# A change to a kernel

A Trainium2 kernel in Tile. Each change is traced through the code before it is run; then its result is given, and at the end why.

## The inputs

From the reference program:

~~~python
kernel_name = 'mk_conv_seq_d4_conv_nchw128_f8d26d'
~~~

The reference program's inputs, by name, type and shape:

~~~text
x: float32 [2, 128, 64, 64]
L0_conv_gn_w: float32 [128]
L0_conv_gn_b: float32 [128]
L0_conv_w_qkv: float32 [384, 128]
L0_conv_b_qkv: float32 [384]
L0_conv_w_proj: float32 [128, 128]
L0_conv_b_proj: float32 [128]
L1_conv_cv1_w: float32 [64, 128, 3, 3]
L1_conv_cv1_g: float32 [64]
L1_conv_cv1_b: float32 [64]
L1_conv_conv0_w: float32 [128, 64, 9, 9]
L1_conv_conv0_g: float32 [128]
L1_conv_conv0_b: float32 [128]
L1_conv_offx_w: float32 [18, 64, 3, 3]
L1_conv_offx_b: float32 [18]
L1_conv_offx_g: float32 [18]
L1_conv_offx_beta: float32 [18]
L1_conv_dscx_w: float32 [128, 64, 9]
L1_conv_dscx_b: float32 [128]
L1_conv_gnx_g: float32 [128]
L1_conv_gnx_b: float32 [128]
L1_conv_offy_w: float32 [18, 64, 3, 3]
L1_conv_offy_b: float32 [18]
L1_conv_offy_g: float32 [18]
L1_conv_offy_beta: float32 [18]
L1_conv_dscy_w: float32 [128, 64, 9]
L1_conv_dscy_b: float32 [128]
L1_conv_gny_g: float32 [128]
L1_conv_gny_b: float32 [128]
L1_conv_fuse_w: float32 [128, 384, 1, 1]
L1_conv_fuse_g: float32 [128]
L1_conv_fuse_b: float32 [128]
L2_conv_w1: float32 [128, 128, 3, 3]
L2_conv_b1: float32 [128]
L2_conv_w2: float32 [128, 128, 3, 3]
L2_conv_b2: float32 [128]
L3_conv_ln_w: float32 [128]
L3_conv_ln_b: float32 [128]
L3_conv_W_in: float32 [512, 128]
L3_conv_conv_w: float32 [256, 1, 4]
L3_conv_conv_b: float32 [256]
L3_conv_W_xp: float32 [40, 256]
L3_conv_W_dt: float32 [256, 8]
L3_conv_b_dt: float32 [256]
L3_conv_A_log: float32 [256, 16]
L3_conv_Dp: float32 [256]
L3_conv_W_out: float32 [128, 256]
L3_conv_W_fuse: float32 [128, 512]
L3_conv_b_fuse: float32 [128]
~~~

## The kernel

This version passes the check below. Parts that the changes do not touch are left out, as marked.

~~~python
from contextlib import ExitStack
import numpy as np
import concourse.bass as bass
import concourse.tile as tile
from concourse import mybir
from concourse.masks import make_identity
from concourse._compat import with_exitstack
F32 = mybir.dt.float32
F16 = mybir.dt.float16
BF16 = mybir.dt.bfloat16
F32R = mybir.dt.float32r
I32 = mybir.dt.int32
AF = mybir.ActivationFunctionType
ALU = mybir.AluOpType
AX = mybir.AxisListType
PSUM = bass.MemoryType.PSUM
P = 128
NB = 2
HW = 64
L = HW * HW
BLK = 512
NBLK = L // BLK
RB = BLK // HW
NH = 4
CH = P // NH
K9 = 9
KC = K9 // 2
HP = HW + 2
H8 = HW + 2 * KC
N_STATE = 16
DTR = 8
VEC = [
# ... lines 33 to 39 left out
VI = {n: i for i, n in enumerate(VEC)}
class Ctx:
    pass
def interior(g, b, r0=0, rows=HW):
    return g.xa[:, b, 1 + r0 : 1 + r0 + rows, 1 : 1 + HW]
def columns(g, b, w0, n):
    return g.xa[:, b, 1 : 1 + HW, 1 + w0 : 1 + w0 + n].rearrange("p h w -> p w h")
def img(t):
    return t.rearrange("p (r w) -> p r w", w=HW)
def vec(g, name):
    i = VI[name]
    return g.vecs[:, i : i + 1]
def group_affine(g, sm, ps_tile, mv, grp, gamma, beta, eps, unbias):
    nc = g.nc
    nc.tensor.matmul(ps_tile[:, 0:1], grp, mv[:, 0:1], start=True, stop=True)
    mg = sm.tile([P, 1], F32, name="ga_mg")
    nc.vector.tensor_copy(mg, ps_tile[:, 0:1])
    dm = sm.tile([P, 1], F32, name="ga_dm")
    nc.vector.tensor_sub(dm, mv[:, 0:1], mg)
    vt = sm.tile([P, 1], F32, name="ga_vt")
    nc.vector.scalar_tensor_tensor(vt, dm, dm, mv[:, 1:2], ALU.mult, ALU.add)
    nc.tensor.matmul(ps_tile[:, 1:2], grp, vt, start=True, stop=True)
    sd = sm.tile([P, 1], F32, name="ga_sd")
    nc.scalar.activation(sd, ps_tile[:, 1:2], AF.Sqrt, bias=eps, scale=unbias)
    rs = sm.tile([P, 1], F32, name="ga_rs")
    nc.vector.reciprocal(rs, sd)
    sc = sm.tile([P, 1], F32, name="ga_sc")
    nc.vector.tensor_mul(sc, rs, gamma)
    tm = sm.tile([P, 1], F32, name="ga_tm")
    nc.vector.tensor_mul(tm, mg, sc)
    sh = sm.tile([P, 1], F32, name="ga_sh")
    nc.vector.tensor_sub(sh, beta, tm)
    return sc, sh
def flat(ap):
    return ap.rearrange("p r w -> p (r w)")
def layer0(g, I):
    nc, tc = g.nc, g.tc
    with ExitStack() as ctx:
        w = ctx.enter_context(tc.tile_pool(name="l0w", bufs=1))
        dr = ctx.enter_context(tc.tile_pool(name="l0dr", bufs=1, space=bass.MemoryType.DRAM))
        wv = w.tile([P, P], F32, name="wv")
        nc.scalar.dma_start(wv, I["wvT"])
        bv = w.tile([P, P], F32, name="bv")
        nc.scalar.dma_start(bv, I["bv"].partition_broadcast(P))
        wp3 = w.tile([96, NH, P], F32, name="wp3")
        nc.scalar.dma_start(wp3, I["wproj3"])
        flag = w.tile([1, 1], I32, name="flag")
        qd = [dr.tile([P, L], F32, name=f"qd{b}") for b in range(NB)]
        kd = [dr.tile([P, L], F32, name=f"kd{b}") for b in range(NB)]
        with ExitStack() as pctx:
            pw = pctx.enter_context(tc.tile_pool(name="l0pw", bufs=1))
            sm = pctx.enter_context(tc.tile_pool(name="l0psm", bufs=2))
            cp = pctx.enter_context(tc.tile_pool(name="l0cp", bufs=3))
            psq = pctx.enter_context(tc.tile_pool(name="l0psq", bufs=3, space=PSUM))
            psg = pctx.enter_context(tc.tile_pool(name="l0psg", bufs=2, space=PSUM))
            wqk = pw.tile([P, 4, P], F32, name="wqk")
            nc.scalar.dma_start(wqk, I["wqkT"])
            grp = pw.tile([P, P], F32, name="grp")
            nc.scalar.dma_start(grp, I["grp_mod"])
            hsel = pw.tile([P, NH], F32, name="hsel")
            nc.scalar.dma_start(hsel, I["hsel"])
            top = pw.tile([P, NB, 2, NBLK], F32, name="top")
            for b in range(NB):
                st = sm.tile([P, NBLK, 6], F32, name="st")
                for k in range(NBLK):
                    nc.vector.bn_stats(st[:, k, :], interior(g, b, k * RB, RB).rearrange("p r w -> p r w"))
                mv = sm.tile([P, 2], F32, name="mv")
                nc.vector.bn_aggr(mv, st.rearrange("p k s -> p (k s)"))
                pg = psg.tile([P, BLK], F32, name="pm")
# ... lines 109 to 113 left out
                for k in range(NBLK):
                    cols = slice(k * BLK, (k + 1) * BLK)
                    xv = interior(g, b, k * RB, RB)
                    cs = cp.tile([P, 2, BLK], F32, name="cs")
                    nc.sync.dma_start(cs, I["cossin"][:, :, cols])
                    for j, (n1, dst) in enumerate((("bq", qd[b]), ("bk", kd[b]))):
                        pq = psq.tile([P, 2, BLK], F32, name="pq")
                        for i in range(2):
                            nc.tensor.matmul(pq[:, i, :], wqk[:, 2 * j + i, :], xv, start=True, stop=True)
                        t1 = sm.tile([P, BLK], F32, name="rt1")
                        nc.vector.scalar_tensor_tensor(t1, pq[:, 0, :], vec(g, n1), cs[:, 0, :], ALU.add, ALU.mult)
                        t2 = sm.tile([P, BLK], F32, name="rt2")
                        nc.vector.scalar_tensor_tensor(t2, pq[:, 1, :], vec(g, n1 + "s"), cs[:, 1, :], ALU.add, ALU.mult)
                        t3 = cp.tile([P, BLK], F32, name="rt3")
# ... lines 128 to 130 left out
            t4 = pw.tile([P, NB, 2], F32, name="t4")
            nc.vector.tensor_reduce(t4, top, AX.X, ALU.max)
            nc.vector.tensor_mul(t4, t4, t4)
            pn = psg.tile([P, BLK], F32, name="pm")
# ... lines 135 to 138 left out
            hn = pw.tile([1, NB, 2, NH], F32, name="hn")
            nc.vector.tensor_copy(hn.rearrange("p b j h -> p (b j h)"), pn[0:1, : NB * 2 * NH])
            pr = pw.tile([1, NB, NH], F32, name="pr")
            nc.vector.tensor_mul(pr, hn[:, :, 0, :], hn[:, :, 1, :])
            ok = pw.tile([1, NB, NH], F32, name="ok")
            nc.vector.tensor_scalar(ok, pr, 81.0, None, ALU.is_lt)
            okm = pw.tile([1, 1], F32, name="okm")
# ... lines 146 to 152 left out
def project_v(g, b, wv, bv, v3, sm, ps_tile):
    nc = g.nc
    nc.gpsimd.memset(v3[:, :, :, 3 * CH :], 1.0)
    for k in range(NBLK):
        xf = sm.tile([P, BLK], F32, name="xf")
# ... lines 158 to 163 left out
        v32 = sm.tile([P, 4, NH, CH], F32, name="v32")
# ... lines 165 to 171 left out
        nc.vector.tensor_copy(dst[:, :, :, 0:CH], v32)
        nc.gpsimd.tensor_sub(v32, v32, dst[:, :, :, 0:CH])
        nc.vector.tensor_copy(dst[:, :, :, CH : 2 * CH], v32)
        nc.gpsimd.tensor_sub(dst[:, :, :, 2 * CH : 3 * CH], v32, dst[:, :, :, CH : 2 * CH])
def attend(g, wv, bv, wp3, qd, kd):
    nc, tc = g.nc, g.tc
    NS = L // P
    GR = 2
    with ExitStack() as ctx:
        kp = ctx.enter_context(tc.tile_pool(name="l0kp", bufs=2))
        qp = ctx.enter_context(tc.tile_pool(name="l0qp", bufs=2))
        vp = ctx.enter_context(tc.tile_pool(name="l0vp", bufs=2))
        sm = ctx.enter_context(tc.tile_pool(name="l0asm", bufs=2))
        ep = ctx.enter_context(tc.tile_pool(name="l0ep", bufs=8))
        pss = ctx.enter_context(tc.tile_pool(name="l0pss", bufs=3, space=PSUM))
        psa = ctx.enter_context(tc.tile_pool(name="l0psa", bufs=2, space=PSUM))
        k4, v3, q4 = {}, {}, {}
        def load_k(b):
            k4[b] = kp.tile([P, NH, NS // 4, P], F32, name="k4")
            for h in range(NH):
                src = kd[b][h * CH : (h + 1) * CH, :].rearrange("p (j r m) -> p j r m", r=4, m=P)
                for r in range(4):
                    nc.sync.dma_start(k4[b][r * CH : (r + 1) * CH, h], src[:, :, r, :])
        def load_q(b, h):
            q4[b, h] = qp.tile([P, L], F32, name="q4")
            for r in range(4):
                nc.sync.dma_start(q4[b, h][r * CH : (r + 1) * CH, :], qd[b][h * CH : (h + 1) * CH, :])
        def load_v(b):
            v3[b] = vp.tile([P, NS, NH, P], BF16, name="v3")
            project_v(g, b, wv, bv, v3[b], sm, lambda: pss.tile([P, GR, BLK], F32, name="ps")[:, 0, :])
        def scores(group):
            ps = pss.tile([P, GR, BLK], F32, name="ps")
            for i, (b, h, qb, kb) in enumerate(group):
                rows = slice((kb % 4) * CH, (kb % 4 + 1) * CH)
                nc.tensor.matmul(
                    ps[:, i, :], k4[b][rows, h, kb // 4, :], q4[b, h][rows, qb * BLK : (qb + 1) * BLK],
                    start=True, stop=True,
                )
            e = ep.tile([P, GR, BLK], F16, name="e16")
            n = len(group)
            nc.scalar.activation(e[:, :n, :], ps[:, :n, :], AF.Exp)
            return e
        acc = None
        def weigh(group, e):
            nonlocal acc
            for i, (b, h, qb, kb) in enumerate(group):
                if kb == 0:
                    acc = psa.tile([P, BLK], F32, name="acc")
                nc.tensor.matmul(acc, v3[b][:, kb, h, :], e[:, i, :], start=(kb == 0), stop=(kb == NS - 1))
                if kb == NS - 1:
                    done.append((b, h, qb, normalise(acc)))
        def normalise(acc):
            rec = sm.tile([96, BLK], F32, name="rec")
            nc.vector.reciprocal(rec[0:32], acc[96:128])
            nc.vector.tensor_copy(rec[32:64], rec[0:32])
            nc.vector.tensor_copy(rec[64:96], rec[0:32])
            an = sm.tile([96, BLK], F32, name="an")
            nc.vector.tensor_tensor(an, acc[0:96], rec, ALU.mult)
            return an
        def project(b, h, qb, an):
            pp = pss.tile([P, GR, BLK], F32, name="ps")
            nc.tensor.matmul(pp[:, 0, :], wp3[:, h, :], an, start=True, stop=True)
            xv = interior(g, b, qb * RB, RB)
            if h == 0:
                nc.vector.scalar_tensor_tensor(xv, img(pp[:, 0, :]), vec(g, "b_proj"), xv, ALU.add, ALU.add)
            else:
                nc.vector.tensor_add(xv, xv, img(pp[:, 0, :]))
        units = [
            (b, h, qb, kb) for b in range(NB) for h in range(NH) for qb in range(NBLK) for kb in range(NS)
        ]
        load_k(0)
# ... lines 243 to 267 left out
def attend_any(g, wv, bv, wp3, qd, kd):
    nc, tc = g.nc, g.tc
    NS = L // P
    with ExitStack() as ctx:
        big = ctx.enter_context(tc.tile_pool(name="l0big", bufs=1))
        sm = ctx.enter_context(tc.tile_pool(name="l0sm", bufs=2))
        at = ctx.enter_context(tc.tile_pool(name="l0at", bufs=2))
        pss = ctx.enter_context(tc.tile_pool(name="l0ps2", bufs=2, space=PSUM))
        pst = ctx.enter_context(tc.tile_pool(name="l0pst", bufs=2, space=PSUM))
        pso = ctx.enter_context(tc.tile_pool(name="l0pso", bufs=1, space=PSUM))
        id16 = big.tile([P, P], F16, name="id16")
        nc.vector.tensor_copy(id16, g.ident)
        for b in range(NB):
            qr = big.tile([P, L], F32, name="qr")
            kr = big.tile([P, L], F32, name="kr")
            nc.sync.dma_start(qr, qd[b])
            nc.sync.dma_start(kr, kd[b])
            v3 = big.tile([P, NS, NH, P], BF16, name="v3s")
            project_v(g, b, wv, bv, v3, sm, lambda: pss.tile([P, 2, BLK], F32, name="ps")[:, 0, :])
            def scores(qt, h):
                rows = slice(h * CH, (h + 1) * CH)
                s16 = at.tile([P, L], F16, name="s16")
                mx = sm.tile([P, 4], F32, name="mx")
                for j in range(4):
                    ps = pss.tile([P, 2, BLK], F32, name="ps")
                    for i in range(2):
                        k0 = (2 * j + i) * BLK
                        nc.tensor.matmul(
                            ps[:, i, :],
                            qr[rows, qt * P : (qt + 1) * P],
                            kr[rows, k0 : k0 + BLK],
                            start=True,
                            stop=True,
                        )
                    nc.vector.tensor_scalar(
                        s16[:, j * 2 * BLK : (j + 1) * 2 * BLK],
                        ps.rearrange("p a b -> p (a b)"),
                        1.0, None, ALU.mult, ALU.max, accum_out=mx[:, j : j + 1],
                    )
                nm16 = sm.tile([P, 1], F16, name="nm16")
                with nc.allow_low_precision("the reference's softmax is in float16"):
                    nc.vector.tensor_reduce(nm16, mx, AX.X, ALU.max, negate=True)
                nm = sm.tile([P, 1], F32, name="nm")
                nc.vector.tensor_scalar(nm, nm16, 8.0, None, ALU.add)
                e16 = at.tile([P, L], F16, name="e16s")
                return s16, nm, e16
            for qt in range(NS):
                aT = sm.tile([96, NH, P], F32, name="aT")
                for h in range(NH):
                    s16, nm, e16 = scores(qt, h)
                    nc.scalar.activation(e16, s16, AF.Exp, bias=nm)
                    pt = at.tile([P, NS, P], F16, name="pt")
                    for j in range(4):
                        pp = pst.tile([P, 8, P], F16, name="pp")
# ... lines 322 to 325 left out
                    po = pso.tile([P, P], F32, name="po")
                    for s in range(NS):
                        nc.tensor.matmul(po, v3[:, s, h, :], pt[:, s, :], start=(s == 0), stop=(s == NS - 1))
                    rec = sm.tile([96, P], F32, name="recs")
                    for j in range(3):
                        nc.vector.reciprocal(rec[32 * j : 32 * j + 32], po[96:128])
                    nc.vector.tensor_tensor(aT[:, h, :], po[0:96], rec, ALU.mult)
                pp = pso.tile([P, P], F32, name="pm")
                for h in range(NH):
                    nc.tensor.matmul(pp, wp3[:, h, :], aT[:, h, :], start=(h == 0), stop=(h == NH - 1))
                xv = interior(g, b, qt * 2, 2)
                nc.vector.scalar_tensor_tensor(xv, img(pp), vec(g, "b_proj"), xv, ALU.add, ALU.add)
def layer1(g, I):
    nc, tc = g.nc, g.tc
    with ExitStack() as ctx:
        big = ctx.enter_context(tc.tile_pool(name="l1big", bufs=1))
        sm = ctx.enter_context(tc.tile_pool(name="l1sm", bufs=2))
        hr = big.tile([P, H8, H8], F32, name="hr")
        fu = big.tile([P, NB, L], F32, name="fu")
        cum = big.tile([50, L], F32, name="cum")
        dsw = big.tile([P, 2, K9, P], F32, name="dsw")
        for b in range(NB):
            nc.scalar.dma_start(dsw[64 * b : 64 * b + 64], I["dscT"])
        grp = big.tile([P, P], F32, name="grp1")
        nc.scalar.dma_start(grp, I["grp_div"])
        fw = big.tile([P, 3, P], F32, name="fw")
        nc.scalar.dma_start(fw, I["fuseT"])
        with ExitStack() as actx:
            a = actx.enter_context(tc.tile_pool(name="l1a", bufs=1))
            ps = actx.enter_context(tc.tile_pool(name="l1ps", bufs=2, space=PSUM))
            cw = a.tile([P, 9, 64], F32, name="cw")
            nc.sync.dma_start(cw, I["cv1T"])
            w0 = a.tile([P, 81, P], F32, name="w0")
# ... lines 359 to 361 left out
            ow = a.tile([P, 9, 50], F32, name="ow")
            nc.scalar.dma_start(ow, I["offT"])
            ov = a.tile([50, 3], F32, name="ov")
            nc.scalar.dma_start(ov, I["offv"])
            cmat = a.tile([50, 50], F32, name="cmat")
            nc.scalar.dma_start(cmat, I["cum"])
            ob = a.tile([50, 1], F32, name="ob")
            nc.vector.scalar_tensor_tensor(ob, ov[:, 0:1], ov[:, 1:2], ov[:, 2:3], ALU.mult, ALU.add)
            hz = a.tile([P, H8, H8], F32, name="hz")
            nc.gpsimd.memset(hz, 0.0)
            for k in range(NBLK):
                r0 = k * RB
                pc = ps.tile([P, BLK], F32, name="pc")
                for b in range(NB):
                    for t in range(9):
                        dy, dx = divmod(t, 3)
                        nc.tensor.matmul(
                            pc[64 * b : 64 * b + 64, :],
                            cw[:, t, :],
                            g.xa[:, b, r0 + dy : r0 + dy + RB, dx : dx + HW],
                            start=(t == 0),
                            stop=(t == 8),
                        )
                nc.scalar.activation(
                    hz[:, KC + r0 : KC + r0 + RB, KC : KC + HW], img(pc), AF.Gelu,
                    bias=vec(g, "cv1_b"), scale=vec(g, "cv1_g"),
                )
            lo, hi = KC, KC + HW
            nc.gpsimd.tensor_copy(hr[:, lo:hi, lo:hi], hz[:, lo:hi, lo:hi])
            nc.gpsimd.tensor_copy(hr[:, 0:lo, lo:hi], hz[:, lo : lo + 1, lo:hi].to_broadcast([P, KC, HW]))
            nc.gpsimd.tensor_copy(hr[:, hi:, lo:hi], hz[:, hi - 1 : hi, lo:hi].to_broadcast([P, KC, HW]))
            nc.gpsimd.tensor_copy(hr[:, :, 0:lo], hr[:, :, lo : lo + 1].to_broadcast([P, H8, KC]))
            nc.gpsimd.tensor_copy(hr[:, :, hi:], hr[:, :, hi - 1 : hi].to_broadcast([P, H8, KC]))
            for k in range(NBLK):
                r0 = k * RB
                pc = ps.tile([P, BLK], F32, name="pc")
                for t in range(9):
                    dy, dx = divmod(t, 3)
                    y0, x0 = r0 + KC - 1 + dy, KC - 1 + dx
                    nc.tensor.matmul(
                        pc[:50, :], ow[:, t, :], hz[:, y0 : y0 + RB, x0 : x0 + HW],
                        start=(t == 0), stop=(t == 8),
                    )
                th = sm.tile([50, BLK], F32, name="th")
                nc.scalar.activation(th, pc[:50, :], AF.Tanh, bias=ob, scale=ov[:, 0:1])
                pu = ps.tile([P, BLK], F32, name="pc")
                nc.tensor.matmul(pu[:50, :], cmat, th, start=True, stop=True)
                nc.vector.tensor_copy(cum[:, k * BLK : (k + 1) * BLK], pu[:50, :])
            for k in range(NBLK):
                r0 = k * RB
                acc = [ps.tile([P, BLK], F32, name=f"acc{b}") for b in range(NB)]
                for t in range(81):
                    dy, dx = divmod(t, 9)
                    for b in range(NB):
                        rows = slice(64 * b, 64 * b + 64)
                        nc.tensor.matmul(
                            acc[b], w0[rows, t, :], hz[rows, r0 + dy : r0 + dy + RB, dx : dx + HW],
                            start=(t == 0), stop=(t == 80),
                        )
                for b in range(NB):
                    o = sm.tile([P, BLK], F32, name="osil")
                    nc.scalar.activation(o, acc[b], AF.Silu, bias=vec(g, "conv0_b"), scale=vec(g, "conv0_g"))
                    pf = ps.tile([P, BLK], F32, name="pf")
                    nc.tensor.matmul(pf, fw[:, 0, :], o, start=True, stop=True)
                    nc.vector.tensor_copy(fu[:, b, k * BLK : (k + 1) * BLK], pf)
        with ExitStack() as bctx:
            bp = bctx.enter_context(tc.tile_pool(name="l1b", bufs=1))
            wk = bctx.enter_context(tc.tile_pool(name="l1wk", bufs=4))
            ps = bctx.enter_context(tc.tile_pool(name="l1ps2", bufs=2, space=PSUM))
            sel = bp.tile([50, K9, NB, 64], F32, name="sel")
# ... lines 432 to 438 left out
            dvec = bp.tile([P, K9], F32, name="dvec")
# ... lines 440 to 442 left out
            for di, nm in enumerate(("x", "y")):
                rows = slice(32 * di, 32 * di + 2 * K9)
                oraw = bp.tile([P, NB, L], F32, name="oraw")
                st = sm.tile([P, NB, NBLK, 6], F32, name="st1")
                for k in range(NBLK):
                    r0 = k * RB
                    cols = slice(k * BLK, (k + 1) * BLK)
                    hats = {}
                    for d in sorted(range(-KC, KC + 1), key=lambda d: -abs(d)):
                        hat = bp.tile([50, BLK], F32, name=f"hat{d + KC}")
                        nc.scalar.activation(hat[rows], cum[rows, cols], AF.Abs, bias=dvec[rows, d + KC : d + KC + 1])
                        nc.scalar.activation(hat[rows], hat[rows], AF.Relu, bias=g.one[rows], scale=-1.0)
                        hats[d] = hat
                    acc = [ps.tile([P, BLK], F32, name=f"acd{b}") for b in range(NB)]
                    order = sorted(range(K9), key=lambda t: -abs(t - KC))
                    for t in order:
                        kk = t - KC
                        feat = None
                        for d in range(-abs(kk), abs(kk) + 1):
                            dy, dx = (d, kk) if di == 0 else (kk, d)
                            hv = hr[:, r0 + KC + dy : r0 + KC + dy + RB, KC + dx : KC + dx + HW]
                            if kk == 0:
                                feat = hv
                                break
                            bc = ps.tile([P, BLK], F32, name="bc")
                            nc.tensor.matmul(
                                bc, sel[rows, t].rearrange("p b c -> p (b c)"), hats[d][rows],
                                start=True, stop=True,
                            )
                            if feat is None:
                                feat = wk.tile([P, RB, HW], F32, name="feat")
                                nc.vector.tensor_tensor(feat, img(bc), hv, ALU.mult)
                            else:
                                pd = wk.tile([P, RB, HW], F32, name="pd")
                                nc.vector.tensor_tensor(pd, img(bc), hv, ALU.mult)
                                eng = nc.vector if n_add % 3 == 2 else nc.gpsimd
                                n_add += 1
                                eng.tensor_add(feat, feat, pd)
# ... lines 481 to 486 left out
                    for b in range(NB):
                        nc.scalar.activation(oraw[:, b, cols], acc[b], AF.Identity, bias=vec(g, f"dsc{nm}_b"))
                        nc.vector.bn_stats(st[:, b, k, :], oraw[:, b, cols])
                for b in range(NB):
                    mv = sm.tile([P, 2], F32, name="mv1")
                    nc.vector.bn_aggr(mv, st[:, b].rearrange("p k s -> p (k s)"))
                    pg = ps.tile([P, BLK], F32, name="pf")
                    sc, sh = group_affine(g, sm, pg, mv, grp, vec(g, f"gn{nm}_g"), vec(g, f"gn{nm}_b"), g.eps5, 1.0)
                    for k in range(NBLK):
                        cols = slice(k * BLK, (k + 1) * BLK)
                        o = sm.tile([P, BLK], F32, name="osil2")
                        nc.scalar.activation(o, oraw[:, b, cols], AF.Silu, bias=sh, scale=sc)
                        pf = ps.tile([P, BLK], F32, name="pf")
                        nc.tensor.matmul(pf, fw[:, 1 + di, :], o, start=True, stop=True)
                        nc.vector.tensor_add(fu[:, b, cols], fu[:, b, cols], pf)
            for b in range(NB):
                for k in range(2):
                    cols = slice(k * L // 2, (k + 1) * L // 2)
                    nc.scalar.activation(fu[:, b, cols], fu[:, b, cols], AF.Silu, bias=vec(g, "fuse_b"), scale=vec(g, "fuse_g"))
            for b in range(NB):
                st = sm.tile([P, NBLK, 6], F32, name="st2")
                for k in range(NBLK):
                    nc.vector.bn_stats(st[:, k, :], fu[:, b, k * BLK : (k + 1) * BLK])
                mv = sm.tile([P, 2], F32, name="mv2")
                nc.vector.bn_aggr(mv, st.rearrange("p k s -> p (k s)"))
                nmean = sm.tile([P, 1], F32, name="nmean")
                nc.vector.tensor_scalar(nmean, mv[:, 0:1], -1.0, None, ALU.mult)
                den = sm.tile([P, 1], F32, name="den")
                nc.vector.tensor_scalar(den, mv[:, 1:2], 4.0 * L / (L - 1.0), 4.0e-4, ALU.mult, ALU.add)
                inv = sm.tile([P, 1], F32, name="inv")
                nc.vector.reciprocal(inv, den)
                for k in range(NBLK // 2):
                    cols = slice(k * 2 * BLK, (k + 1) * 2 * BLK)
                    e = sm.tile([P, 2 * BLK], F32, name="gate")
                    nc.scalar.activation(e, fu[:, b, cols], AF.Square, bias=nmean)
                    nc.scalar.activation(e, e, AF.Sigmoid, bias=g.half, scale=inv)
                    nc.vector.tensor_mul(e, e, fu[:, b, cols])
                    xv = interior(g, b, k * 2 * RB, 2 * RB)
                    nc.gpsimd.tensor_add(xv, xv, img(e))
def layer2(g, I):
    nc, tc = g.nc, g.tc
    with ExitStack() as ctx:
        a = ctx.enter_context(tc.tile_pool(name="l2a", bufs=1))
        ps = ctx.enter_context(tc.tile_pool(name="l2ps", bufs=4, space=PSUM))
        ws = []
        for n in (1, 2):
            wt = a.tile([P, 9, P], F32, name=f"w{n}")
            nc.sync.dma_start(wt, I[f"w{n}T"])
            ws.append(wt)
        b23 = a.tile([P, 1], F32, name="b23")
        nc.vector.tensor_scalar(b23, vec(g, "b2"), 1.0 / 3.0, None, ALU.mult)
        ta = a.tile([P, NB, HP, HP], F32, name="ta")
        nc.gpsimd.memset(ta, 0.0)
        for step in range(3):
            for j, (src, wt) in enumerate(((g.xa, ws[0]), (ta, ws[1]))):
                for b in range(NB):
                    for k in range(NBLK):
                        r0 = k * RB
                        pc = ps.tile([P, BLK], F32, name="pc2")
                        for t in range(9):
                            dy, dx = divmod(t, 3)
                            nc.tensor.matmul(
                                pc, wt[:, t, :], src[:, b, r0 + dy : r0 + dy + RB, dx : dx + HW],
                                start=(t == 0), stop=(t == 8),
                            )
                        if j == 0:
                            nc.scalar.activation(
                                ta[:, b, 1 + r0 : 1 + r0 + RB, 1 : 1 + HW], img(pc), AF.Relu, bias=vec(g, "b1")
                            )
                        else:
                            xv = interior(g, b, r0, RB)
                            nc.vector.scalar_tensor_tensor(xv, img(pc), 1.0 / 3.0, xv, ALU.mult, ALU.add)
                            nc.scalar.activation(xv, xv, AF.Relu if step == 2 else AF.Identity, bias=b23)
def layer3(g, I, out):
    nc, tc = g.nc, g.tc
    NJ = 4
    NNG = N_STATE // NJ
    HB = 3
    with ExitStack() as ctx:
        a = ctx.enter_context(tc.tile_pool(name="l3a", bufs=1))
        dr = ctx.enter_context(tc.tile_pool(name="l3dr", bufs=2, space=bass.MemoryType.DRAM))
        psd = ctx.enter_context(tc.tile_pool(name="l3psd", bufs=3, space=PSUM))
        psb = ctx.enter_context(tc.tile_pool(name="l3psb", bufs=2, space=PSUM))
        psy = ctx.enter_context(tc.tile_pool(name="l3psy", bufs=1, space=PSUM))
        psm = ctx.enter_context(tc.tile_pool(name="l3psm", bufs=2, space=PSUM))
        winz = a.tile([P, 2, P], F32, name="winz")
        nc.sync.dma_start(winz, I["winzT"])
        wxp = a.tile([P, 2, 40], F32, name="wxp")
        nc.sync.dma_start(wxp, I["wxpT"])
        wdt = a.tile([40, 2, P], F32, name="wdt")
        nc.sync.dma_start(wdt[32:40], I["wdtT"])
        am = a.tile([P, 2, 4, NNG], F32, name="am")
        nc.sync.dma_start(am, I["alog4"])
        nc.scalar.activation(am, am, AF.Exp)
        nc.vector.tensor_scalar(am, am, -1.0, None, ALU.mult)
        onesm = a.tile([P, P], F32, name="onesm")
        nc.vector.memset(onesm, 1.0 / P)
        mt = a.tile([P, 2, 4, P], F32, name="mt")
        wcs = a.tile([P, 2, 4, P], F32, name="wcs")
        with ExitStack() as sctx:
            st = sctx.enter_context(tc.tile_pool(name="l3st", bufs=1))
            wout = st.tile([P, 2, P], F32, name="wout")
            nc.sync.dma_start(wout, I["wout"])
            wfu = st.tile([P, 4, P], F32, name="wfu")
            nc.sync.dma_start(wfu, I["wfuseT"])
            for hf in range(2):
                pw = psb.tile([P, BLK], F32, name="pbc")
                nc.tensor.matmul(pw, wout[:, hf, :], wfu.rearrange("p d o -> p (d o)"), start=True, stop=True)
                nc.vector.tensor_copy(mt[:, hf].rearrange("p d o -> p (d o)"), pw)
            winx = st.tile([P, 2, P], F32, name="winx")
            nc.sync.dma_start(winx, I["winX"])
            for hf in range(2):
                pw = psb.tile([P, BLK], F32, name="pbc")
                for s in range(4):
                    ws = st.tile([P, P], F32, name="ws", bufs=2)
                    nc.vector.tensor_scalar(ws, winx[:, hf, :], vec(g, f"cw{hf}_{3 - s}"), None, ALU.mult)
                    nc.tensor.transpose(pw[:, s * P : (s + 1) * P], ws, g.ident)
                nc.vector.tensor_copy(wcs[:, hf].rearrange("p s o -> p (s o)"), pw)
        d4 = ctx.enter_context(tc.tile_pool(name="l3d4", bufs=2))
        wk = ctx.enter_context(tc.tile_pool(name="l3wk", bufs=4))
        up = ctx.enter_context(tc.tile_pool(name="l3u", bufs=2))
        ck = ctx.enter_context(tc.tile_pool(name="l3ck", bufs=2))
        sel = a.tile([4 * N_STATE, 2 * NNG, NJ, 32], F32R, name="sel")
        for p0 in (0, 32):
            nc.vector.tensor_copy(
                sel[p0 : p0 + 32].rearrange("p n j c -> p (n j) c"),
                g.ident[p0 : p0 + 32, p0 : p0 + 32].unsqueeze(2).to_broadcast([32, 32, 32]),
            )
        fold = a.tile([P, 32], F32, name="fold")
        for j in range(NJ):
            nc.vector.tensor_copy(fold[32 * j : 32 * j + 32], g.ident[32 * j : 32 * j + 32, 32 * j : 32 * j + 32])
        hl = a.tile([P, 2, NNG, 4, 1], F32, name="hl")
        xns = [a.tile([P, HW + 2 * HB, HW], F32, name=f"xn{b}") for b in range(NB)]
        N = {}
        def ln_mean(b, k):
            N["mean"] = psb.tile([P, BLK], F32, name="pbc")
            nc.tensor.matmul(N["mean"], onesm, interior(g, b, k * RB, RB), start=True, stop=True)
        def ln_square(b, k):
            xc = N["xc"] = ck.tile([P, BLK], F32, name="xc", bufs=1)
            nc.vector.tensor_sub(img(xc), interior(g, b, k * RB, RB), img(N["mean"]))
            N["sq"] = ck.tile([P, BLK], F32, name="sq", bufs=1)
            nc.scalar.activation(N["sq"], xc, AF.Square)
        def ln_var(b, k):
            N["var"] = psb.tile([P, BLK], F32, name="pbc")
            nc.tensor.matmul(N["var"], onesm, N["sq"], start=True, stop=True)
        def ln_scale(b, k):
            nc.scalar.activation(N["sq"], N["var"], AF.Ln, bias=g.eps5)
            nc.scalar.activation(N["sq"], N["sq"], AF.Exp, scale=-0.5)
            nc.gpsimd.tensor_mul(N["xc"], N["xc"], N["sq"])
        def ln_store(b, k):
            xn = xns[b]
            nc.scalar.activation(
                flat(xn[:, HB + k * RB : HB + (k + 1) * RB, :]), N["xc"], AF.Identity, bias=vec(g, "ln_b"), scale=vec(g, "ln_w")
            )
        def columns_halo(b):
            xn = xns[b]
            top, bot = xn[:, 0:HB, :], xn[:, HB + HW :, :]
            nc.gpsimd.tensor_copy(top[:, :, 1:], xn[:, HW : HW + HB, : HW - 1])
            nc.gpsimd.memset(top[:, :, 0:1], 0.0)
            nc.gpsimd.tensor_copy(bot[:, :, : HW - 1], xn[:, HB : 2 * HB, 1:])
            nc.gpsimd.memset(bot[:, :, HW - 1 :], 0.0)
        def rows_halo(b):
            nc.gpsimd.memset(xns[b][:, HB - 1, HW - HB :], 0.0)
            nc.gpsimd.memset(xns[b][:, HB + HW, :HB], 0.0)
        dirs = ((2, True, False), (3, True, True), (0, False, False), (1, False, True))
        blocks = [
            (b, nd, c)
            for b in range(NB)
            for nd in range(4)
            for c in (range(NBLK - 1, -1, -1) if dirs[nd][2] else range(NBLK))
        ]
        NBK = len(blocks)
        S = {}
        def window(blk, shift):
            b, nd, c = blk
            xn = xns[b]
            if dirs[nd][1]:
                r0 = HB - shift
                return xn[:, r0 : r0 + HW, c * RB : (c + 1) * RB].rearrange("p h w -> p w h")
            f0 = HB * HW + c * BLK - shift
            return flat(xn)[:, f0 : f0 + BLK]
        def shaped(blk, t):
            return img(t) if dirs[blk[1]][1] else t
        def conv(i, hf):
            blk = blocks[i]
            sgn = -1 if dirs[blk[1]][2] else 1
            pu = S[i]["pu", hf] = psm.tile([P, BLK], F32, name="pm3")
            for s in range(4):
                nc.tensor.matmul(shaped(blk, pu), wcs[:, hf, s, :], window(blk, sgn * s), start=(s == 0), stop=(s == 3))
        def conv_silu(i):
            u = S[i]["u"] = up.tile([P, 2, BLK], F32, name="u")
            for hf in range(2):
                nc.scalar.activation(u[:, hf, :], S[i].pop(("pu", hf)), AF.Silu, bias=vec(g, f"cb_{hf}"))
            nc.scalar.preload_act_table_set("natural_log_exp_and_others")
        def zproj(i):
            S[i]["pz"] = []
            for hf in range(2):
                pz = psm.tile([P, BLK], F32, name="pm3")
                nc.tensor.matmul(shaped(blocks[i], pz), winz[:, hf, :], window(blocks[i], 0), start=True, stop=True)
                S[i]["pz"].append(pz)
        def zproj_silu(i):
            z = S[i]["z"] = up.tile([P, 2, BLK], F32, name="z", bufs=1)
            for hf, pz in enumerate(S[i].pop("pz")):
                nc.scalar.activation(z[:, hf, :], pz, AF.Silu)
            nc.scalar.preload_act_table_set("natural_log_exp_and_others")
        def xproj(i):
            S[i]["px"] = px = psm.tile([P, BLK], F32, name="pm3")
            for hf in range(2):
                nc.tensor.matmul(px[:40, :], wxp[:, hf, :], S[i]["u"][:, hf, :], start=(hf == 0), stop=(hf == 1))
        def xproj_copy(i):
            px = S[i].pop("px")
            S[i]["xd"] = ck.tile([40, BLK], F32, name="xd", bufs=1)
            nc.scalar.copy(S[i]["xd"][32:40], px[32:40, :])
            bc = S[i]["bc"] = ck.tile([4 * N_STATE, BLK], F32R, name="bc")
            nc.scalar.copy(bc[0:32], px[0:32, :])
            nc.vector.tensor_sub(bc[32:64], px[0:32, :], bc[0:32].bitcast(F32))
        def delta(i):
            S[i]["pdt"] = []
            for hf in range(2):
                pdt = psm.tile([P, BLK], F32, name="pm3")
                nc.tensor.matmul(pdt, wdt[32:40, hf, :], S[i]["xd"][32:40], start=True, stop=True)
                S[i]["pdt"].append(pdt)
        def softplus(i, hf):
            pdt = S[i]["pdt"][hf]
            dd = ck.tile([P, 2, BLK], F32, name="dd")
            e = ck.tile([P, BLK], F32, name="e")
            nc.scalar.activation(e, pdt, AF.Abs, bias=vec(g, f"bdt_{hf}"))
            nc.scalar.activation(dd[:, 0, :], pdt, AF.Relu, bias=vec(g, f"bdt_{hf}"))
            nc.scalar.activation(e, e, AF.Exp, scale=-1.0)
            nc.scalar.activation(e, e, AF.Ln, bias=g.one)
            S[i]["dd", hf] = dd, e
        def spread(i, hf):
            s_ = S[i]
            dd, e = s_.pop(("dd", hf))
            nc.gpsimd.tensor_add(dd[:, 0, :], dd[:, 0, :], e)
            nc.gpsimd.tensor_mul(dd[:, 1, :], dd[:, 0, :], s_["u"][:, hf, :])
            dx = dr.tile([P, 2, BLK], F32, name="dx")
            nc.sync.dma_start(dx, dd)
            dd4 = d4.tile([P, 2, 4, BLK], F32, name="dd4")
# ... lines 726 to 730 left out
        def weights(k):
            i, hf, ng = groups[k]
            s_ = S[i]
            pb = psb.tile([P, BLK], F32, name="pbc")
            nc.tensor.matmul(pb, sel[:, ng].rearrange("p j c -> p (j c)"), s_["bc"], start=True, stop=True)
            if hf == 0:
                pc = psb.tile([P, BLK], F32, name="pbc")
                nc.tensor.matmul(pc, sel[:, NNG + ng].rearrange("p j c -> p (j c)"), s_["bc"], start=True, stop=True)
                s_["pb", ng], s_["pc", ng] = pb, pc
            G[k] = {"pb": pb, "db": wk.tile([P, 4, BLK], F32, name="db")}
        def copies(k, n):
            i, hf, ng = groups[k]
            if hf == 0:
                t = ck.tile([P, BLK], F32, name=f"{n}4_{ng}", bufs=1)
                nc.scalar.copy(t, S[i].pop(("p" + n, ng)))
                S[i][n, ng] = t
        def db_dve(k):
            i, hf, ng = groups[k]
            x, n = G[k], 3
            nc.vector.tensor_tensor(
                x["db"][:, :n, :], x["pb"].unsqueeze(1).to_broadcast([P, n, BLK]), S[i]["d4", hf][:, 1, :n, :], ALU.mult
            )
        def db_pool(k):
            i, hf, ng = groups[k]
            x, n = G[k], 3
            nc.gpsimd.tensor_tensor(
                x["db"][:, n:, :], S[i]["b", ng].unsqueeze(1).to_broadcast([P, 4 - n, BLK]), S[i]["d4", hf][:, 1, n:, :], ALU.mult
            )
        def expo(k, q):
            i, hf, ng = groups[k]
            da = psd.tile([P, BLK], F32, name="da")
            nc.scalar.activation(da, S[i]["d4", hf][:, 0, q, :], AF.Exp, scale=am[:, hf, q, ng : ng + 1])
            G[k]["da", q] = da
        def scan(k, q):
            i, hf, ng = groups[k]
            d0, d1 = G[k].pop(("da", q)), G[k]["db"][:, q, :]
            if dirs[blocks[i][1]][2]:
                d0, d1 = d0[:, ::-1], d1[:, ::-1]
            first = i % NBLK == 0
            nc.vector.tensor_tensor_scan(d1, d0, d1, 0.0 if first else hl[:, hf, ng, q, :], ALU.mult, ALU.add)
        def keep(k):
            i, hf, ng = groups[k]
            last = 0 if dirs[blocks[i][1]][2] else BLK - 1
            nc.scalar.copy(hl[:, hf, ng], G[k]["db"][:, :, last : last + 1])
        def cmul(k):
            i, hf, ng = groups[k]
            for h in range(2):
                v = G[k]["db"][:, 2 * h : 2 * h + 2, :]
                nc.gpsimd.tensor_mul(v, v, S[i]["c", ng].unsqueeze(1).to_broadcast([P, 2, BLK]))
        def sums(k):
            i, hf, ng = groups[k]
            if ng == 0:
                S[i]["y", hf] = psy.tile([P, BLK], F32, name="py")
            for q in range(4):
                nc.tensor.matmul(
                    S[i]["y", hf][32 * q : 32 * q + 32, :], fold, G[k]["db"][:, q, :],
                    start=(ng == 0), stop=(ng == NNG - 1),
                )
            del G[k]
        def gate(i, hf):
            s_ = S[i]
            gt = s_["gt", hf] = ck.tile([P, BLK], F32, name="gt")
            nc.vector.scalar_tensor_tensor(
                gt, s_["u"][:, hf, :], vec(g, f"dp_{hf}"), s_.pop(("y", hf)), ALU.mult, ALU.add
            )
        def gate_z(i, hf):
            gt = S[i]["gt", hf]
            nc.gpsimd.tensor_mul(gt, gt, S[i]["z"][:, hf, :])
        def finish(i):
            b, nd, c = blocks[i]
            s_ = S.pop(i)
            pf = psm.tile([P, BLK], F32, name="pm3")
            for hf in range(2):
                nc.tensor.matmul(pf, mt[:, hf, dirs[nd][0], :], s_["gt", hf], start=(hf == 0), stop=(hf == 1))
            xv = columns(g, b, c * RB, RB) if dirs[nd][1] else interior(g, b, c * RB, RB)
            if nd == 0:
                nc.vector.scalar_tensor_tensor(xv, img(pf), vec(g, "b_fuse"), xv, ALU.add, ALU.add)
            elif nd < 3:
                nc.vector.tensor_add(xv, xv, img(pf))
            else:
                res = ck.tile([P, BLK], F32, name="res", bufs=1)
                nc.vector.tensor_add(img(res), xv, img(pf))
                nc.sync.dma_start(out[b, :, c * BLK : (c + 1) * BLK], res)
        groups = [(i, hf, ng) for i in range(NBK) for hf in range(2) for ng in range(NNG)]
        G = {}
        def begin(i):
            if i < NBK:
                S[i] = {}
                if i % (4 * NBLK) == 0:
                    columns_halo(blocks[i][0])
                if i % (4 * NBLK) == 2 * NBLK:
                    rows_halo(blocks[i][0])
                conv(i, 0)
        def front(i, slot):
            if i < NBK:
                if slot == 0:
                    conv(i, 1)
                elif slot == 1:
                    conv_silu(i)
                    xproj(i)
                elif slot == 2:
                    xproj_copy(i)
                    delta(i)
                elif slot == 3:
                    softplus(i, 0)
                elif slot == 4:
                    spread(i, 0)
                    softplus(i, 1)
                elif slot == 5:
                    spread(i, 1)
            if 0 < i <= NBK and slot == 5:
                zproj(i - 1)
            if 0 < i <= NBK and slot == 6:
                zproj_silu(i - 1)
            if slot == 7:
                begin(i + 1)
        LN = {4: ln_mean, 5: ln_square, 6: ln_var, 7: ln_scale, 8: ln_store}
        def next_norm(i, slot):
            for j, s in ((i, slot), (i - 1, slot + 8)):
                b, k = divmod(j, 4 * NBLK)
                k -= 4 * NBLK - 2 - NBLK
                if j >= 0 and b + 1 < NB and 0 <= k < NBLK and s in LN:
                    LN[s](b + 1, k)
        with tc.manual_schedule():
            nc.scalar.preload_act_table_set("natural_log_exp_and_others")
            for k in range(NBLK):
                for s in LN.values():
                    s(0, k)
            begin(0)
            for slot in range(8):
                front(0, slot)
            weights(0)
            copies(0, "b")
            copies(0, "c")
            db_dve(0)
            db_pool(0)
            units = [(k, q) for k in range(len(groups)) for q in range(4)]
            AHEAD = 2
            for u in range(AHEAD):
                expo(*units[u])
            for k in range(len(groups) + 8):
                i, slot = divmod(k, 8)
                live = k < len(groups)
# ... lines 874 to 906 left out
def body(ctx, tc, I, out, layers=(0, 1, 2, 3), dump=None):
    nc = tc.nc
    g = Ctx()
    g.nc, g.tc = nc, tc
    keep = ctx.enter_context(tc.tile_pool(name="keep", bufs=1))
    g.xa = keep.tile([P, NB, HP, HP], F32, name="xa")
    for b in range(NB):
        nc.sync.dma_start(interior(g, b), I["x"][b].rearrange("c (h w) -> c h w", w=HW))
    for e in (0, HP - 1):
        nc.gpsimd.memset(g.xa[:, :, e, :], 0.0)
        nc.gpsimd.memset(g.xa[:, :, 1 : HP - 1, e], 0.0)
    g.vecs = keep.tile([P, len(VEC)], F32, name="vecs")
    nc.scalar.dma_start(g.vecs, I["vecs"])
    g.ident = keep.tile([P, P], F32, name="ident")
    make_identity(nc, g.ident)
    cst = keep.tile([P, 4], F32, name="cst")
    for i, v in enumerate((1e-6, 1e-5, 1.0, 0.5)):
        nc.vector.memset(cst[:, i : i + 1], v)
    g.eps6, g.eps5, g.one, g.half = (cst[:, i : i + 1] for i in range(4))
    if 0 in layers:
        layer0(g, I)
    if 1 in layers:
        layer1(g, I)
    if 2 in layers:
        layer2(g, I)
    if 3 in layers:
        layer3(g, I, out)
    else:
        for b in range(NB):
            nc.sync.dma_start(out[b].rearrange("c (h w) -> c h w", w=HW), interior(g, b))
def _constants():
    dh = P // 2
    inv_freq = 1.0 / 10000.0 ** (np.arange(0, dh, 2, dtype=np.float32) / dh)
    f = np.arange(HW, dtype=np.float32)[:, None] * inv_freq[None, :]
    fh = np.broadcast_to(f[:, None, :], (HW, HW, P // 4))
    fw = np.broadcast_to(f[None, :, :], (HW, HW, P // 4))
    freqs = np.concatenate([fh, fw], axis=-1).reshape(L, dh)
    scale = 1.0 / np.sqrt(np.sqrt(CH))
    sign = np.tile(np.array([-1.0, 1.0], np.float32), P // 2)[:, None]
    cossin = scale * np.stack(
        [np.repeat(np.cos(freqs), 2, axis=1).T, sign * np.repeat(np.sin(freqs), 2, axis=1).T], axis=1
    )
# ... lines 949 to 960 left out
def _arrays(i):
# ... lines 962 to 969 left out
    cols = {
        "gn_w": l0["gn_w"], "gn_b": l0["gn_b"], "bq": bq, "bqs": swap(bq), "bk": bk, "bks": swap(bk),
        "b_proj": l0["b_proj"], "cv1_g": two(l1["cv1_g"]), "cv1_b": two(l1["cv1_b"]),
        "b1": l2["b1"], "b2": l2["b2"], "ln_w": l3["ln_w"], "ln_b": l3["ln_b"], "b_fuse": l3["b_fuse"],
    }
    for n in ("conv0_g", "conv0_b", "dscx_b", "gnx_g", "gnx_b", "dscy_b", "gny_g", "gny_b", "fuse_g", "fuse_b"):
# ... lines 976 to 1011 left out
def kernel(**inputs):
# ... lines 1013 to 1016 left out
    for name, a in _arrays(inputs).items():
        arrays[f"in_{name}"] = a
        aps[name] = nc.dram_tensor(f"in_{name}", a.shape, mybir.dt.from_np(a.dtype), kind="ExternalInput").ap()
    out = nc.dram_tensor("out_0", (NB, P, L), F32, kind="ExternalOutput").ap()
# ... lines 1021 to 1025 left out
~~~

## The check

Each version is built for the chip and then run in the instruction-level simulator with its race detector on. The run must end, and the outputs must be finite and agree with the reference within bounds. A version can fail by a data race, a semaphore race, a deadlock, NaN or inf, wrong values, a read of memory that it has not written, or a refusal by the build. The simulator fills memory that was never written with NaN and refuses most reads of bytes that still belong to an earlier tile. Tile gives a tile its slot at its first write; tiles of one tag take their slots in the order in which the code first writes them, while other ready work may be reordered; a deadlock over slots is found when the kernel is built.

## Change 1, to the kernel above

~~~diff
--- before.py
+++ after.py
@@ -577,8 +577,6 @@
         nc.sync.dma_start(wdt[32:40], I["wdtT"])
         am = a.tile([P, 2, 4, NNG], F32, name="am")
         nc.sync.dma_start(am, I["alog4"])
-        nc.scalar.activation(am, am, AF.Exp)
-        nc.vector.tensor_scalar(am, am, -1.0, None, ALU.mult)
         onesm = a.tile([P, P], F32, name="onesm")
         nc.vector.memset(onesm, 1.0 / P)
         mt = a.tile([P, 2, 4, P], F32, name="mt")
@@ -619,24 +617,24 @@
         xns = [a.tile([P, HW + 2 * HB, HW], F32, name=f"xn{b}") for b in range(NB)]
         N = {}
         def ln_mean(b, k):
-            N["mean"] = psb.tile([P, BLK], F32, name="pbc")
-            nc.tensor.matmul(N["mean"], onesm, interior(g, b, k * RB, RB), start=True, stop=True)
+            N[k, "mean"] = psb.tile([P, BLK], F32, name="pbc")
+            nc.tensor.matmul(N[k, "mean"], onesm, interior(g, b, k * RB, RB), start=True, stop=True)
         def ln_square(b, k):
-            xc = N["xc"] = ck.tile([P, BLK], F32, name="xc", bufs=1)
-            nc.vector.tensor_sub(img(xc), interior(g, b, k * RB, RB), img(N["mean"]))
-            N["sq"] = ck.tile([P, BLK], F32, name="sq", bufs=1)
-            nc.scalar.activation(N["sq"], xc, AF.Square)
+            xc = N[k, "xc"] = ck.tile([P, BLK], F32, name="xc")
+            nc.vector.tensor_sub(img(xc), interior(g, b, k * RB, RB), img(N[k, "mean"]))
+            N[k, "sq"] = ck.tile([P, BLK], F32, name="sq")
+            nc.scalar.activation(N[k, "sq"], xc, AF.Square)
         def ln_var(b, k):
-            N["var"] = psb.tile([P, BLK], F32, name="pbc")
-            nc.tensor.matmul(N["var"], onesm, N["sq"], start=True, stop=True)
+            N[k, "var"] = psb.tile([P, BLK], F32, name="pbc")
+            nc.tensor.matmul(N[k, "var"], onesm, N[k, "sq"], start=True, stop=True)
         def ln_scale(b, k):
-            nc.scalar.activation(N["sq"], N["var"], AF.Ln, bias=g.eps5)
-            nc.scalar.activation(N["sq"], N["sq"], AF.Exp, scale=-0.5)
-            nc.gpsimd.tensor_mul(N["xc"], N["xc"], N["sq"])
+            nc.scalar.activation(N[k, "sq"], N[k, "var"], AF.Ln, bias=g.eps5)
+            nc.scalar.activation(N[k, "sq"], N[k, "sq"], AF.Exp, scale=-0.5)
+            nc.gpsimd.tensor_mul(N[k, "xc"], N[k, "xc"], N[k, "sq"])
         def ln_store(b, k):
             xn = xns[b]
             nc.scalar.activation(
-                flat(xn[:, HB + k * RB : HB + (k + 1) * RB, :]), N["xc"], AF.Identity, bias=vec(g, "ln_b"), scale=vec(g, "ln_w")
+                flat(xn[:, HB + k * RB : HB + (k + 1) * RB, :]), N[k, "xc"], AF.Identity, bias=vec(g, "ln_b"), scale=vec(g, "ln_w")
             )
         def columns_halo(b):
             xn = xns[b]
@@ -853,9 +851,12 @@
                     LN[s](b + 1, k)
         with tc.manual_schedule():
             nc.scalar.preload_act_table_set("natural_log_exp_and_others")
-            for k in range(NBLK):
-                for s in LN.values():
-                    s(0, k)
+            nc.scalar.activation(am, am, AF.Exp)
+            nc.vector.tensor_scalar(am, am, -1.0, None, ALU.mult)
+            for t in range(NBLK + 4):
+                for s in (8, 7, 6, 5, 4):
+                    if 0 <= t + 4 - s < NBLK:
+                        LN[s](0, t + 4 - s)
             begin(0)
             for slot in range(8):
                 front(0, slot)
~~~

### Trace

1. The diff, hunk by hunk.
 - Hunk 1 removes the Exp and the negation of `am` from the setup of `layer3`.
 - Hunk 2 keys the entries of `N` by `k`. It also drops `bufs=1` from tags `xc` and `sq` in pool `ck` (`bufs=2`). Tag `pbc` in `psb` keeps its 2 slots.
 - Hunk 3 puts the two `am` instructions inside `tc.manual_schedule()`. It replaces the block-by-block norm of image 0 with a skewed loop over `t` in 0..11, in stage order 8, 7, 6, 5, 4.

2. `am`: who writes it before the first read? `nc.sync.dma_start(am, I["alog4"])` fills it. The Exp and then the VectorE multiply by -1.0 now run before `begin(0)`. Its reader is `expo`, with `scale=am[:, hf, q, ng : ng + 1]`, first called by `expo(*units[u])` later in the text. These are tracked tile accesses, and Tile generates their semaphores. `mt` and `wcs` do not read `am`. The operands are unchanged in SBUF and in dtype. This one closes.

3. Keys of `N`: does each read find its own write? `ln_square(b, k)` reads `N[k, "mean"]`, set by `ln_mean` with the same `k`. `ln_var` reads `N[k, "sq"]` from `ln_square`. `ln_scale` reads `N[k, "var"]`, and `ln_store` reads `N[k, "xc"]`. The skewed loop calls stage `s` with `k = t + 4 - s`, so block 0 meets stages 4 to 8 at t = 0 to 4 and block 7 at t = 7 to 11. `range(NBLK + 4)` ends at 11, so `ln_store(0, 7)` is reached. In the main loop `next_norm` passes one `k` through all five stages, and image 1 overwrites each key before reading it. Names are sound.

4. PSUM tag `pbc`, 2 slots, in order of first writes.
 - t=0: M0 takes slot 0. t=1: `square(0)` reads M0, then M1 takes slot 1.
 - t=2: `var(0)` takes slot 0, whose reader `square(0)` is already issued. `square(1)` reads M1, and M2 takes slot 1.
 - t=3: `scale(0)` reads V0, V1 takes slot 0, `square(2)` reads M2, and M3 takes slot 1.
 - t=7: `scale(4)`, V5, `square(6)`, M7 follow the same pattern. At t=8 to 10 only V6, V7 and their readers remain.
 Every new holder comes after the old holder's last reader in the text. Each tile of 512 fp32 is 2048 bytes, one bank. No fault here.

5. Tag `sq`, 2 slots. `sq(0)` is written at t=1 and last read in `ln_scale(0, 0)` at t=3. `sq(2)` is first written at t=3 in stage 5, and stage 7 precedes stage 5 in that trip. Two slots are enough.

6. Tag `xc`, 2 slots. `xc(0)` is written at t=1 by `nc.vector.tensor_sub`, multiplied by `sq` in `ln_scale` at t=3, and read last by `ln_store(0, 0)` at t=4. `xc(1)` is written at t=2. `xc(2)` is first written at t=3, stage 5. Does a slot exist for it? Slot 0 is freed only by the store of block 0, which stands in trip t=4. The Square of block 2 stands before that store on ScalarE. If the block keeps written order, VectorE's subtraction of block 2 waits for the store of block 0, while that store waits behind a Square that needs the subtraction's result. The Trainium skill's PSUM page states that the ScalarE queue is strict FIFO, so the Square cannot be overtaken once issued. Three slots would be live where two exist. If ready work may be reordered inside the block, the store, which needs only the GpSimd multiply, could be placed ahead. The printed lines do not show how `manual_schedule` orders, so this is strong but depends on that order.

7. SBUF space: two tags grow from one 2048-byte slot to two, 4096 bytes in all. Is there room? Per partition, with 32-byte padding:
 - `keep`: `xa` 2·66·66·4 = 34848, `ident` 512, `cst` 32, `vecs` about 160 from the column names visible (its list is left out). Total about 35552.
 - `l3a`: `winz` 1024, `wxp` 320, `wdt` 1024, `am` 128, `onesm` 512, `mt` 4096, `wcs` 4096, `sel` 8·4·32·4 = 4096, `fold` 128, `hl` 128, two `xn` of 70·64·4 = 17920 making 35840. Total 51392.
 - `l3d4`: `dd4` 16384 twice, 32768. `l3wk`: `db` 8192 four times, 32768. `l3u`: `u` 4096 twice plus `z` 4096, 12288.
 - `l3ck` before: `xc` 2048, `sq` 2048, `xd` 2048, `bc` 4096, `dd` 8192, `e` 4096, four `b4_` 8192, four `c4_` 8192, `gt` 4096, `res` 2048. Total 45056; after the change 49152.
 The pool `l3st` is closed by then and is not counted.
 Before: 35552 + 51392 + 32768 + 32768 + 12288 + 45056 = 209824. After: 213920.

8. The limit. The Trainium skill's SBUF page gives 224 KiB active per partition on trn2, less 16 KiB of DMA-descriptor scratch, about 208 KiB usable. That is about 229376 - 16384 = 212992. The version before fits with about 3,000 bytes over; the version after exceeds it by about 928. The uncertainty in `vecs` is tens of bytes, too little to close that gap. Tiles in left-out lines of `layer3` could only add. All these pools belong to `layer3`'s still-open context or to `keep`, so no bytes are shared between them.

9. Does other code contradict that limit? The second part of `layer1` sums to `keep` 35552, `l1big` 81152, `l1sm` about 22464, `l1b` 55872 and `l1wk` 16384. That is about 211424 from the printed lines, below about 208 KiB. It agrees with the limit of step 8.

10. Weighing. The names, `am`, `pbc` and `sq` close. Two faults remain: the pools of `layer3` pass the usable SBUF by about 0.9 KiB, and `xc` needs three slots where two exist. The space fault follows from tag sizes and `bufs` on every schedule, while the slot cycle depends on the order kept inside the manual block. The forecast is a build refused for lack of SBUF space, with the deadlock over `xc` as the next outcome if the usable space is larger than stated.

Verdict before the run: the build refuses it (chance of passing: 6 in 100).

### Result

The version was refused by the build.

~~~text
ValueError: Not enough space for pool "l3ck" with 48 kb per partition, max_allocated=0 in MemoryType.SB. There was 46.9375 kb per partition left
  Pool allocated at kernel.py:606
  line 1023, in kernel: body(tc, aps, out)
~~~

## Trying a fix

Steps 7 and 8 found it: pool "l3ck" needs their 49152 bytes, 48 kb, against 46.9375 kb left, so 1088 bytes are missing. Step 6's third live `xc` also needs a slot; squaring into `xn` removes both `sq` slots and pays for it.

~~~diff
--- before.py
+++ after.py
@@ -621,7 +621,7 @@
             nc.tensor.matmul(N[k, "mean"], onesm, interior(g, b, k * RB, RB), start=True, stop=True)
         def ln_square(b, k):
-            xc = N[k, "xc"] = ck.tile([P, BLK], F32, name="xc")
+            xc = N[k, "xc"] = ck.tile([P, BLK], F32, name="xc", bufs=3)
             nc.vector.tensor_sub(img(xc), interior(g, b, k * RB, RB), img(N[k, "mean"]))
-            N[k, "sq"] = ck.tile([P, BLK], F32, name="sq")
+            N[k, "sq"] = flat(xns[b][:, HB + k * RB : HB + (k + 1) * RB, :])
             nc.scalar.activation(N[k, "sq"], xc, AF.Square)
         def ln_var(b, k):
~~~

`l3ck` becomes 48 - 4 + 2 = 46 kb, below 46.9375. At t=3 blocks 0, 1 and 2 hold the three `xc` slots, and at t=4 the store of block 0 precedes the subtraction of block 3. Rows of `xn` serve as scratch before `ln_store` overwrites them; no halo or window reads them earlier. The new ordering of that store after the multiply's read is a tracked dependency. A left-out line or a hidden scheduling fault is the remaining risk. Chance of passing: 88 in 100.

The patched version passed the check.

The run confirms the space sum: `l3ck` at 46 kb fits, and no deadlock, race or wrong value showed; the patched version was not run on a chip. The patch cures the fault and keeps the skewed loop; it gives `xc` one slot more than the change did. It gives up the separate `sq` tiles and adds no wait, since `ln_store` already followed the multiply through `xc`. That `xc` needs its third slot is not proven: no run tried two slots alone.

## Why change 1 failed

The deciding rule is that all slots of a pool must fit in the partition space that the open pools leave; it comes from the build's message. Tiles of one tag share the pool's `bufs` slots unless the call sets its own `bufs`. Before the change, `bufs=1` on `xc` and `sq` kept the pool at 45056 bytes, and each block was normalised to its end before the next began, so one slot of each was enough.

On a chip. The build refuses this version, so no program exists and nothing reaches a chip.

The trace in hindsight. The forecast was right, by the right cause. Steps 7 and 8 decided it, and the pool's sum in step 7 is exact. The excess of 928 is near but not exact. The true shortfall is 160 bytes larger: the limit in step 8 is only approximate.

One clause of step 4 is false: "At t=8 to 10 only V6, V7 and their readers remain". At t=8 `scale(5)` still reads V5 and `square(7)` still reads M7. Both reads come in time for the slots, so the step's conclusion holds.

Step 6 left open how `manual_schedule` orders the block, and its deadlock over `xc` was not run. The patched version gives `xc` three slots, so the pattern cannot arise there, and its pass does not show whether two would have deadlocked. The runs settle the space doubt only.

To carry over. When a change gives a tag more slots or larger tiles, as by dropping a `bufs=1` override, or adds a tag, add up that pool's tags and the other open pools in bytes against the usable partition space. Two extra 2 KiB slots were enough to overflow it here.
